# A change to a kernel

A Trainium2 kernel in Tile for eight cores. Each change is traced through the code before it is run; then its result is given, and at the end why.

## The inputs

From the reference program:

~~~python
kernel_name = 'mk_seq_postln_d1_jaxref_r8_26aad3'
_drawn_inputs = setup_float32
def setup_float32(seed: int=0):
    np.random.seed(seed)
    _w = jnp.asarray
    def _L0_attn_setup():
        import jax, jax.numpy as jnp
        import numpy as np
        import math
        NUM_HEADS = 8
        D_HEAD = 128
        DEPTH = 1
        LAMBDA_INIT = 0.8 - 0.6 * math.exp(-0.3 * DEPTH)
        EPS = 1e-05
        key = jax.random.key(0)
        ks = jax.random.split(key, 10)
        B, N, D = (2, 256, 128)
        s = 0.02
        return {'X': jax.random.normal(ks[0], (B, N, D), jnp.float32), 'Wq': jax.random.normal(ks[1], (2 * D_HEAD * NUM_HEADS, D), jnp.float32) * s, 'Wk': jax.random.normal(ks[2], (2 * D_HEAD * NUM_HEADS, D), jnp.float32) * s, 'Wv': jax.random.normal(ks[3], (2 * D_HEAD * NUM_HEADS, D), jnp.float32) * s, 'Wo': jax.random.normal(ks[4], (D, 2 * D_HEAD * NUM_HEADS), jnp.float32) * s, 'lambda_q1': jax.random.normal(ks[5], (NUM_HEADS, D_HEAD), jnp.float32) * 0.1, 'lambda_k1': jax.random.normal(ks[6], (NUM_HEADS, D_HEAD), jnp.float32) * 0.1, 'lambda_q2': jax.random.normal(ks[7], (NUM_HEADS, D_HEAD), jnp.float32) * 0.1, 'lambda_k2': jax.random.normal(ks[8], (NUM_HEADS, D_HEAD), jnp.float32) * 0.1, 'rms_scale': jnp.ones((2 * D_HEAD,), jnp.float32)}
    _L0_attn_in = _L0_attn_setup()
    def _L0_ffn_setup():
        import jax, jax.numpy as jnp
        import numpy as np
        NUM_EXPERTS = 8
        EXPERT_CAPACITY = 2.0
        key = jax.random.key(0)
        k1, k2, k3, k4 = jax.random.split(key, 4)
        B, T, C, H, E = (4, 512, 128, 512, NUM_EXPERTS)
        x = jax.random.normal(k1, (B, T, C), jnp.float32)
        gate_w = jax.random.normal(k2, (C, E), jnp.float32) * 0.02
        w1 = jax.random.normal(k3, (E, C, H), jnp.float32) * 0.02
        w2 = jax.random.normal(k4, (E, H, C), jnp.float32) * 0.02
        return {'x': x, 'gate_w': gate_w, 'w1': w1, 'w2': w2}
    _L0_ffn_in = _L0_ffn_setup()
    _d = {'L0_attn_X': _L0_attn_in['X'], 'L0_attn_Wq': _L0_attn_in['Wq'], 'L0_attn_Wk': _L0_attn_in['Wk'], 'L0_attn_Wv': _L0_attn_in['Wv'], 'L0_attn_Wo': _L0_attn_in['Wo'], 'L0_attn_lambda_q1': _L0_attn_in['lambda_q1'], 'L0_attn_lambda_k1': _L0_attn_in['lambda_k1'], 'L0_attn_lambda_q2': _L0_attn_in['lambda_q2'], 'L0_attn_lambda_k2': _L0_attn_in['lambda_k2'], 'L0_attn_rms_scale': _L0_attn_in['rms_scale'], 'L0_ffn_gate_w': _L0_ffn_in['gate_w'], 'L0_ffn_w1': _L0_ffn_in['w1'], 'L0_ffn_w2': _L0_ffn_in['w2']}
    _x0 = _d['L0_attn_X']
    _d['L0_attn_X'] = jax.random.normal(jax.random.fold_in(jax.random.key(0), 1), (2, 1024, 128), dtype=_x0.dtype)
    del _x0
    return _d
def setup_float32(seed=0):
    import zlib
    import numpy as np
    out = dict(_drawn_inputs(seed))
    spreads = {'L0_attn_rms_scale': (1.0, 0.2)}
    factors = {'L0_attn_lambda_k2': 3.025, 'L0_ffn_gate_w': 5.373, 'L0_ffn_w1': 4.805, 'L0_ffn_w2': 4.739}
    for name, (base, spread) in spreads.items():
        noise = np.random.default_rng([zlib.crc32(name.encode()), seed]).standard_normal(out[name].shape)
        drawn = base * np.exp(spread * noise) if base else spread * noise
        out[name] = jnp.asarray(drawn.astype(out[name].dtype))
    for name, factor in factors.items():
        out[name] = (out[name] * factor).astype(out[name].dtype)
    return out
def setup_inputs():
    return {k: jnp.asarray(v).astype(jnp.bfloat16) for k, v in setup_float32(0).items()}
~~~

## The kernel

This version passes the check below.

~~~python
import math
import concourse.bass as bass
from concourse import mybir
from concourse.libnrt import PhysicalAddress, get_dma_mask_from_physical, logical_to_physical_core_id
from concourse.masks import make_identity
F32 = mybir.dt.float32
F16 = mybir.dt.float16
BF = mybir.dt.bfloat16
ALU = mybir.AluOpType
ACTF = mybir.ActivationFunctionType
ENG = mybir.EngineType
LAMBDA_INIT = 0.8 - 0.6 * math.exp(-0.3)
SCALE = 1.0 / math.sqrt(128.0)
EPS = 1e-5
GROUP = [list(range(8))]
ROUNDS = 4
CAND = 32
S_MIN = 1.0
S_MAX = 32768.0
def input_shard_spec():
    return {"L0_attn_X": ("core_a", None, None)}
def kernel(tc, ins, outs):
    nc = tc.nc
    with tc.manual_schedule(engines={ENG.PE, ENG.Activation, ENG.DVE, ENG.Pool, ENG.SP}):
        kernel_body(tc, nc, ins, outs)
def kernel_body(tc, nc, ins, outs):
    X = ins["L0_attn_X"]
    out = outs[0]
    with tc.sbuf_pool(name="cst", bufs=1) as cst, tc.sbuf_pool(
        name="work", bufs=3
    ) as work, tc.psum_pool(name="pM", bufs=1) as pM:
        wqo = cst.tile([128, 2, 128], BF, name="wqo")
        wko = cst.tile([128, 2, 128], BF, name="wko")
        wvo = cst.tile([128, 2, 128], BF, name="wvo")
        woo = cst.tile([128, 128, 2], BF, name="woo")
        wq0 = cst.tile([128, 2, 128], BF, name="wq0")
        wk0 = cst.tile([128, 2, 128], BF, name="wk0")
        xk = cst.tile([128, 8, 128], BF, name="xk")
        w1 = cst.tile([128, 8, 512], BF, name="w1")
        w2 = cst.tile([128, 8, 4, 128], BF, name="w2")
        gw = cst.tile([128, 8], BF, name="gw")
        gs = cst.tile([128, 2], BF, name="gs")
        lam4 = cst.tile([8, 4, 128], BF, name="lam4")
        Wq, Wk, Wv, Wo = (ins["L0_attn_W" + c] for c in "qkvo")
        pairs = "(p j) d -> p j d"
        z = cst.tile([128, 2, 128], F32, name="z")
        warm = cst.tile([128, 512], BF, name="warm")
        idb = cst.tile([128, 128], BF, name="idb")
        nc.scalar.dma_start(out=xk[:], in_=X[0].rearrange("(p t) d -> p t d", t=8))
        pid_sp = nc.sync.partition_id()
        hrow = bass.ds(pid_sp * 256, 256)
        nc.scalar.dma_start(out=wq0[:], in_=Wq[0:256, :].rearrange(pairs, j=2))
        nc.scalar.dma_start(out=wk0[:], in_=Wk[0:256, :].rearrange(pairs, j=2))
        nc.vector.memset(warm[:], 0.0)
        make_identity(nc, idb[:])
        nc.scalar.preload_act_table_set("natural_log_exp_and_others")
        nc.sync.dma_start(out=wqo[:], in_=Wq[hrow, :].rearrange(pairs, j=2))
        nc.sync.dma_start(out=wko[:], in_=Wk[hrow, :].rearrange(pairs, j=2))
        nc.sync.dma_start(out=gw[:], in_=ins["L0_ffn_gate_w"][:, :])
        nc.sync.dma_start(out=gs[:], in_=ins["L0_attn_rms_scale"].rearrange("(p j) -> p j", j=2))
        nc.sync.dma_start(out=woo[:], in_=Wo[:, hrow].rearrange("d (p j) -> d p j", j=2))
        nc.sync.dma_start(out=wvo[:], in_=Wv[hrow, :].rearrange(pairs, j=2))
        for i, n in enumerate(("lambda_q1", "lambda_k1", "lambda_q2", "lambda_k2")):
            nc.sync.dma_start(out=lam4[:, i], in_=ins["L0_attn_" + n][:, :])
        idf = cst.tile([128, 128], F32, name="idf")
        idh = cst.tile([128, 128], F16, name="idh")
        idc = cst.tile([128, 136], F16, name="idc")
        onesf = cst.tile([128, 128], F32, name="onesf")
        onesb = cst.tile([128, 128], BF, name="onesb")
        onesh = cst.tile([128, 128], F16, name="onesh")
        mhalf = cst.tile([128, 2], F32, name="mhalf")
        epst = cst.tile([128, 1], F32, name="epst")
        xk1 = cst.tile([128, 8, 130], BF, name="xk1")
        nc.vector.memset(onesb[:], 1.0)
        nc.vector.memset(onesf[:], 1.0)
        nc.vector.memset(onesh[:], 1.0)
        nc.vector.memset(mhalf[:], -0.5)
        nc.vector.memset(epst[:], EPS)
        nc.vector.memset(xk1[:, :, 128:130], 1.0)
        ci = cst.tile([128, CAND], mybir.dt.int32, name="ci")
        cand = cst.tile([128, ROUNDS, CAND], F32, name="cand")
        step = cst.tile([128, ROUNDS, CAND], F32, name="step")
        candl = cst.tile([128, CAND + 1], F32, name="candl")
        stepl = [cst.tile([128, CAND + 1], F32, name="stepl%d" % b) for b in range(2)]
        nc.vector.tensor_copy(idf[:], idb[:])
        nc.vector.tensor_copy(idh[:, 0:128], idb[:])
        nc.vector.tensor_scalar(idc[:, 0:128], idb[:], -1.0 / 128, None, op0=ALU.add)
        nc.gpsimd.tensor_copy(xk1[:, 0:4, 0:128], xk[:, 0:4])
        nc.gpsimd.tensor_copy(xk1[:, 4:8, 0:128], xk[:, 4:8])
        allo = cst.tile([128, 2, 2, 4, 128], BF, name="allo")
        xoT = cst.tile([128, 256], BF, name="xoT")
        xT = cst.tile([128, 8, 128], BF, name="xT")
        M0 = cst.tile([128, 256], F16, name="M0")
        ownM = cst.tile([128, 256], F16, name="ownM")
        ownG = cst.tile([128, 264], F16, name="ownG")
        allM = cst.tile([128, 8, 256], F16, name="allM")
        allG = cst.tile([128, 8, 264], F16, name="allG")
        QT = cst.tile([128, 8, 512], F16, name="QT")
        nlam = cst.tile([128, 8], F32, name="nlam")
        acc = cst.tile([128, 2, 136], F32, name="acc")
        gsf = cst.tile([128, 2], F32, name="gsf")
        gwc = cst.tile([128, 8], F32, name="gwc")
        gwl = cst.tile([128, 8], F16, name="gwl")
        woT = cst.tile([128, 2, 136], F16, name="woT")
        rall = cst.tile([128, 8, 2, 2], F32, name="rall")
        okc = cst.tile([128, 1], F32, name="okc")
        flag = cst.tile([1, 1], mybir.dt.int32, name="flag")
        pid = nc.vector.partition_id()
        pid_pool = nc.gpsimd.partition_id()
        own_x = xk[:].rearrange("p (j c) d -> p j c d", j=2)[:, :, bass.ds(pid % 4, 1)].rearrange("p j o d -> p j (o d)")
        x1 = cst.tile([128, 2, 128], F32, name="x1")
        x1b = cst.tile([128, 2, 128], BF, name="x1b")
        x1lo = cst.tile([128, 2, 128], BF, name="x1lo")
        x1T = cst.tile([128, 256], BF, name="x1T")
        p = cst.tile([128, 2, 8], F32, name="p")
        pall = cst.tile([128, 8, 16], F32, name="pall")
        tall = cst.tile([128, 8, 2], F32, name="tall")
        wm = cst.tile([128, 2, 8], F32, name="wm")
        st = cst.tile([128, 2, 6], F32, name="st")
        mv = cst.tile([128, 2, 2], F32, name="mv")
        rstd = cst.tile([128, 2], F32, name="rstd")
        fin = cst.tile([128, 2, 128], BF, name="fin")
        def rstd_of(j):
            nc.scalar.activation(rstd[:, j : j + 1], mv[:, j, 1:2], ACTF.Ln, bias=epst[:])
            nc.scalar.activation(rstd[:, j : j + 1], rstd[:, j : j + 1], ACTF.Exp, scale=-0.5)
        mxn = cst.tile([128, 2], F32, name="mxn")
        gd = cst.tile([128, 2, 8], F32, name="gd")
        se = cst.tile([128, 2], F32, name="se")
        pe = cst.tile([128, 2, 8], F32, name="pe")
        def gate_max(j):
            nc.vector.tensor_reduce(mxn[:, j : j + 1], acc[:, j, 128:136], axis=mybir.AxisListType.X, op=ALU.max)
        def gate_sub(j):
            nc.vector.tensor_scalar(gd[:, j], acc[:, j, 128:136], mxn[:, j : j + 1], None, op0=ALU.subtract)
        def gate_exp(j):
            nc.scalar.activation(
                pe[:, j], gd[:, j], ACTF.Exp, scale=rstd[:, j : j + 1], accum_out=se[:, j : j + 1]
            )
        def x1b_of(j):
            nc.vector.tensor_scalar(x1b[:, j], acc[:, j, 0:128], rstd[:, j : j + 1], None, op0=ALU.mult)
        def x1T_of(j, t):
            nc.tensor.transpose(t[:], x1b[:, j], idb[:])
            nc.vector.tensor_copy(x1T[:, j * 128 : j * 128 + 128], t[:])
        def gate_p(j):
            nc.vector.reciprocal(se[:, j : j + 1], se[:, j : j + 1])
            nc.vector.tensor_scalar(p[:, j], pe[:, j], se[:, j : j + 1], None, op0=ALU.mult)
        ve = cst.tile([128, 1], F32, name="ve")
        vj = cst.tile([128, 128], F32, name="vj")
        gt = cst.tile([128, 8], F32, name="gt")
        gq = cst.tile([128, 8], F32, name="gq")
        def gate_half(j):
            nc.vector.tensor_scalar(
                gd[:, j], acc[:, j, 128:136], mxn[:, j : j + 1], 0.5, op0=ALU.subtract, op1=ALU.mult
            )
        def rstd_pool(j):
            nc.vector.tensor_tensor_reduce(
                out=vj[:], in0=acc[:, j, 0:128], in1=acc[:, j, 0:128], scale=1.0 / 128, scalar=EPS,
                op0=ALU.mult, op1=ALU.add, accum_out=ve[:],
            )
            nc.gpsimd.tensor_tensor(rstd[:, j : j + 1], ve[:], mhalf[:, 0:1], op=ALU.pow)
        def gate_tanh(j):
            nc.scalar.activation(gt[:], gd[:, j], ACTF.Tanh, scale=rstd[:, j : j + 1])
            nc.vector.tensor_scalar(gq[:], gt[:], -1.0, 1.0, op0=ALU.mult, op1=ALU.add)
            nc.vector.reciprocal(gq[:], gq[:])
            nc.vector.scalar_tensor_tensor(
                out=pe[:, j], in0=gt[:], scalar=1.0, in1=gq[:], op0=ALU.add, op1=ALU.mult, accum_out=se[:, j : j + 1]
            )
        EARLY = 8
        SOON = (1, 2, 3, 4, 0, 5)
        hps = {}
        hts = {}
        def f1_mm(e, j, half=None):
            if (e, j) not in hps:
                pool, tag = (pM, "mB") if (e, j) == (0, 0) else (py, "Y") if j == 0 and 4 <= e < 7 else (ph, "h")
                hps[e, j] = pool.tile([128, 4, 128], F32, tag=tag, name="h")
            for k in range(4) if half is None else (2 * half, 2 * half + 1):
                nc.tensor.matmul(
                    hps[e, j][:, k], lhsT=w1[:, e, bass.ds(k, 128, 4)], rhs=x1T[:, j * 128 : j * 128 + 128],
                    start=True, stop=True,
                )
        def f1_gelu(e, j):
            hts[e, j] = work.tile([128, 4, 128], BF, tag="hT", bufs=16, name="hT")
            nc.scalar.activation(hts[e, j][:], hps[e, j][:], ACTF.Gelu)
        def norm(rs, lam, us, js, P):
            t1 = {}
            for j in js:
                nc.vector.reciprocal(rs[:, j], us[j][:, :, 128])
            for j in js:
                t1[j] = work.tile([128, 128], F32, tag="t1%d" % j, name="t1")
                nc.vector.tensor_scalar(
                    t1[j][:], us[j][:, 1, 0:128], rs[:, j, 1:2], lam, op0=ALU.mult, op1=ALU.mult
                )
            for j in js:
                nc.vector.scalar_tensor_tensor(
                    out=P[:, j], in0=us[j][:, 0, 0:128], scalar=rs[:, j, 0:1], in1=t1[j][:],
                    op0=ALU.mult, op1=ALU.add,
                )
        def fmisc(shape, dt):
            v = hps[2, 0][:].rearrange("p k n -> p (k n)").bitcast(dt)
            if len(shape) == 2:
                return v[:, 0 : shape[1]]
            return v[:, 0 : shape[1] * shape[2]].rearrange("p (a b) -> p a b", a=shape[1])
        def safe_attention(x1p):
            with tc.sbuf_pool(name="fb", bufs=1) as fb:
                nc.scalar.preload_act_table_set("natural_log_exp_and_others")
                xTf = fb.tile([128, 8, 128], F32, name="xTf")
                xoTf = fb.tile([128, 256], F32, name="xoTf")
                nc.vector.tensor_copy(xTf[:], xT[:])
                nc.vector.tensor_copy(xoTf[:], xoT[:])
                t = fmisc([128, 2, 128], F32)
                for j in range(2):
                    nc.tensor.matmul(
                        t[:, j], lhsT=xoT[:, j * 128 : j * 128 + 128], rhs=idc[:, 0:128], start=True, stop=True
                    )
                nc.vector.tensor_copy(acc[:, :, 0:128], t)
                t = fmisc([128, 2, 8], F32)
                for j in range(2):
                    nc.tensor.matmul(
                        t[:, j], lhsT=xoTf[:, j * 128 : j * 128 + 128], rhs=gwc[:], start=True, stop=True
                    )
                nc.vector.tensor_copy(acc[:, :, 128:136], t[:])
                with tc.For_i(0, 8, 1) as h:
                    rows = bass.ds(h * 256, 256)
                    wq = fb.tile([128, 2, 128], BF, tag="wq", name="wq")
                    wk = fb.tile([128, 2, 128], BF, tag="wk", name="wk")
                    nc.sync.dma_start(out=wq[:], in_=Wq[rows, :].rearrange("(m p) d -> p m d", m=2))
                    nc.sync.dma_start(out=wk[:], in_=Wk[rows, :].rearrange("(m p) d -> p m d", m=2))
                    us = fb.tile([128, 2, 2, 129], F32, tag="us", name="us")
                    with tc.For_i(0, 2, 1) as m:
                        wqm = fb.tile([128, 128], BF, tag="wqm", name="wqm")
                        wkm = fb.tile([128, 128], BF, tag="wkm", name="wkm")
                        nc.vector.tensor_copy(wqm[:], wq[:, bass.ds(m, 1)].rearrange("p o d -> p (o d)"))
                        nc.vector.tensor_copy(wkm[:], wk[:, bass.ds(m, 1)].rearrange("p o d -> p (o d)"))
                        Mf = fb.tile([128, 128], F32, tag="Mf", name="Mf")
                        Qf = fb.tile([128, 128], F32, tag="Qf", name="Qf")
                        t = fmisc([128, 128], F32)
                        nc.tensor.matmul(t[:], lhsT=wqm[:], rhs=wkm[:], start=True, stop=True)
                        nc.vector.tensor_copy(Mf[:], t[:])
                        with tc.For_i(0, 2, 1) as j:
                            xj = fb.tile([128, 128], F32, tag="xj", name="xj")
                            nc.vector.tensor_copy(xj[:], xoTf[:, bass.ds(j * 128, 128)])
                            t = fmisc([128, 128], F32)
                            nc.tensor.matmul(t[:], lhsT=Mf[:], rhs=xj[:], start=True, stop=True)
                            nc.vector.tensor_copy(Qf[:], t[:])
                            s = [hps[k, 0][:].rearrange("p k n -> p (k n)") for k in (0, 3)]
                            for k in range(2):
                                nc.tensor.matmul(
                                    s[k], lhsT=Qf[:],
                                    rhs=xTf[:, 4 * k : 4 * k + 4].rearrange("p t q -> p (t q)"), start=True, stop=True,
                                )
                            mx2 = fb.tile([128, 2], F32, tag="mx2", name="mx2")
                            mx = fb.tile([128, 1], F32, tag="mx", name="mx")
                            e = fb.tile([128, 8, 128], F16, tag="e", name="fe")
                            eT = fb.tile([128, 8, 128], F16, tag="eT", name="feT")
                            for k in range(2):
                                nc.vector.tensor_reduce(mx2[:, k : k + 1], s[k], axis=mybir.AxisListType.X, op=ALU.max)
                            nc.vector.tensor_reduce(mx[:], mx2[:], axis=mybir.AxisListType.X, op=ALU.max)
                            nc.vector.tensor_scalar(mx[:], mx[:], -SCALE, None, op0=ALU.mult)
                            for k in range(2):
                                nc.scalar.activation(
                                    e[:, 4 * k : 4 * k + 4].rearrange("p t q -> p (t q)"), s[k], ACTF.Exp, scale=SCALE,
                                    bias=mx[:],
                                )
                            t = fmisc([128, 8, 128], F16)
                            for k in range(8):
                                nc.tensor.transpose(t[:, k], e[:, k], idh[:, 0:128])
                            nc.vector.tensor_copy(eT[:], t[:])
                            u = fmisc([128, 129], F32)
                            for k in range(8):
                                nc.tensor.matmul(
                                    u[:], lhsT=eT[:, k], rhs=xk1[:, k, 0:129], start=(k == 0), stop=(k == 7)
                                )
                            nc.vector.tensor_copy(us[:, bass.ds(j, 1), bass.ds(m, 1)].rearrange("p o m f -> p (o m f)"), u[:])
                    P = fb.tile([128, 2, 128], F16, tag="P", name="fP")
                    PT = fb.tile([128, 2, 128], F16, tag="PT", name="fPT")
                    ss = fb.tile([128, 2], F32, tag="ss", name="fss")
                    junk = fb.tile([128, 128], F32, tag="junk", name="fjunk")
                    rs = fb.tile([128, 2, 2], F32, tag="rs", name="frs")
                    lam = fb.tile([128, 1], F32, tag="lam", name="flam")
                    nc.vector.tensor_copy(lam[:], nlam[:, bass.ds(h, 1)])
                    norm(rs, lam[:], [us[:, j] for j in range(2)], (0, 1), P)
                    t = fmisc([128, 2, 128], F16)
                    for j in range(2):
                        nc.tensor.transpose(t[:, j], P[:, j], idh[:, 0:128])
                    nc.vector.tensor_copy(PT[:], t[:])
                    for j in range(2):
                        gn = fmisc([128, 264], F32)
                        nc.tensor.matmul(
                            gn[:], lhsT=PT[:, j], rhs=allG[:, bass.ds(h, 1)].rearrange("p o f -> p (o f)"),
                            start=True, stop=True,
                        )
                        nc.vector.tensor_tensor_reduce(
                            out=junk[:], in0=gn[:, 0:128], in1=P[:, j], scale=1.0 / 256, scalar=EPS,
                            op0=ALU.mult, op1=ALU.add, accum_out=ss[:, j : j + 1],
                        )
                        nc.scalar.activation(ss[:, j : j + 1], ss[:, j : j + 1], ACTF.Ln)
                        nc.scalar.activation(ss[:, j : j + 1], ss[:, j : j + 1], ACTF.Exp, scale=-0.5)
                        nc.vector.scalar_tensor_tensor(
                            out=acc[:, j], in0=gn[:, 128:264], scalar=ss[:, j : j + 1], in1=acc[:, j],
                            op0=ALU.mult, op1=ALU.add,
                        )
                for j in range(2):
                    nc.vector.bn_stats(st[:, j], acc[:, j, 0:128])
                    nc.vector.bn_aggr(mv[:, j], st[:, j])
                for j in range(2):
                    gate_max(j)
                    gate_sub(j)
                    rstd_of(j)
                    x1b_of(j)
                    gate_exp(j)
                    gate_p(j)
                    if j:
                        nc.tensor.transpose(x1p[:], x1b[:, j], idb[:])
                    else:
                        x1T_of(j, fmisc([128, 128], BF))
                nc.scalar.preload_act_table_set("gelu_and_others")
                for e in SOON:
                    for k in range(4):
                        nc.tensor.matmul(
                            hps[2, 0][:, k], lhsT=w1[:, e, bass.ds(k, 128, 4)], rhs=x1T[:, 0:128], start=True, stop=True
                        )
                    nc.scalar.activation(hts[e, 0][:], hps[2, 0][:], ACTF.Gelu)
                for e in range(EARLY):
                    if e not in SOON:
                        f1_mm(e, 0)
        def misc(shape, dt, tag="mA", name="misc"):
            return pM.tile(shape, dt, tag=tag, name=name)
        with tc.psum_pool(name="pS", bufs=3) as pS, tc.psum_pool(name="pU", bufs=3) as pU:
            def heat(n, cols=512):
                t = pU.tile([128, 512], F32, tag="U", name="heat") if cols == 256 else misc([128, 512], F32, "mA")
                for _ in range(n):
                    nc.tensor.matmul(t[:, 0:cols], lhsT=warm[:, 0:128], rhs=warm[:, 0:cols], start=True, stop=True)
            def maps(dst, wq, wk, ts):
                for j in range(2):
                    for m in range(2):
                        nc.tensor.matmul(
                            ts[m][:], lhsT=wq[m * 64 : m * 64 + 64, j], rhs=wk[m * 64 : m * 64 + 64, j],
                            start=(j == 0), stop=(j == 1),
                        )
                nc.scalar.copy(dst[:, 0:128], ts[0][:])
                nc.vector.tensor_copy(dst[:, 128:256], ts[1][:])
            def own_maps():
                maps(ownM, wqo, wko, [pU.tile([128, 128], F32, tag="U", name="pmap") for _ in range(2)])
            def own_gate():
                nc.vector.tensor_copy(gsf[:], gs[:])
                t = misc([128, 8], F32, tag="mB", name="pgm")
                nc.tensor.matmul(t[:], lhsT=onesb[:], rhs=gw[:], start=True, stop=True)
                nc.vector.scalar_tensor_tensor(
                    out=gwc[:], in0=t[:], scalar=-1.0 / 128, in1=gw[:], op0=ALU.mult, op1=ALU.add
                )
                nc.vector.tensor_copy(idc[:, 128:136], gwc[:])
            def own_wo():
                t = misc([128, 2, 136], F32, tag="mA", name="pwo")
                for j in range(2):
                    nc.tensor.matmul(t[:, j], lhsT=woo[:, :, j], rhs=idc[:], start=True, stop=True)
                for j in range(2):
                    nc.vector.tensor_scalar(
                        woT[:, j], t[:, j], gsf[:, j : j + 1], 1.0 - LAMBDA_INIT, op0=ALU.mult, op1=ALU.mult
                    )
            def own_gn():
                t = misc([128, 264], F32, tag="mB", name="pgn")
                for j in range(2):
                    nc.tensor.matmul(t[:, 0:128], lhsT=wvo[:, j], rhs=wvo[:, j], start=(j == 0), stop=(j == 1))
                for j in range(2):
                    nc.tensor.matmul(t[:, 128:264], lhsT=wvo[:, j], rhs=woT[:, j], start=(j == 0), stop=(j == 1))
                nc.vector.tensor_copy(ownG[:], t[:])
            pid_pe = nc.tensor.partition_id()
            heat(7, 256)
            tq = pS.tile([128, 2, 128], BF, tag="S", name="pxo")
            for j in range(2):
                nc.tensor.transpose(
                    tq[:, j], xk[:, bass.ds(pid_pe % 4 + 4 * j, 1), :].rearrange("p o d -> p (o d)"), idb[:]
                )
            nc.vector.tensor_copy(xoT[:], tq[:].rearrange("p j q -> p (j q)"))
            tk = [pS.tile([128, 4, 128], BF, tag="S", name="pxk") for _ in range(2)]
            def keys(k0):
                for k in (k0, k0 + 1):
                    nc.tensor.transpose(tk[k0 // 4][:, k % 4], xk[:, k], idb[:])
            keys(0)
            nc.scalar.copy(xT[:, 0:2], tk[0][:, 0:2])
            maps(M0, wq0, wk0, [misc([128, 128], F32, tag=tag, name="pmap") for tag in ("mA", "mB")])
            own_maps()
            def emit_q(h, src):
                if h == 0:
                    for m, eng in ((0, nc.vector.tensor_copy), (1, nc.scalar.copy)):
                        t = misc([128, 256], F32, tag="mA" if m == 0 else "mB", name="pq0")
                        nc.tensor.matmul(
                            t[:], lhsT=src[:, m * 128 : m * 128 + 128], rhs=xoT[:], start=True, stop=True
                        )
                        eng(QT[:, h, m * 256 : m * 256 + 256], t[:])
                    return
                t = pS.tile([128, 512], F32, tag="S", name="pq")
                for m in range(2):
                    nc.tensor.matmul(
                        t[:, m * 256 : m * 256 + 256], lhsT=src[:, m * 128 : m * 128 + 128], rhs=xoT[:],
                        start=True, stop=True,
                    )
                nc.vector.tensor_copy(QT[:, h], t[:])
            emit_q(0, M0)
            keys(2)
            nc.scalar.copy(xT[:, 2:4], tk[0][:, 2:4])
            keys(4)
            keys(6)
            nc.vector.tensor_copy(xT[:, 4:8], tk[1][:])
            ls = cst.tile([8, 2], F32, name="ls")
            le = cst.tile([8, 2], F32, name="le")
            def lam_a():
                pr = work.tile([8, 128], F32, name="pr")
                for i in range(2):
                    nc.vector.tensor_tensor_reduce(
                        out=pr[:], in0=lam4[:, 2 * i], in1=lam4[:, 2 * i + 1], scale=1.0, scalar=0.0,
                        op0=ALU.mult, op1=ALU.add, accum_out=ls[:, i : i + 1],
                    )
                nc.scalar.activation(le[:], ls[:], ACTF.Exp)
                nc.vector.tensor_tensor(gwl[:], gwc[:], idc[:, 128:136], op=ALU.subtract)
            def lam_b():
                nl8 = cst.tile([8, 1], F32, name="nl8")
                nc.vector.scalar_tensor_tensor(
                    out=nl8[:], in0=le[:, 1:2], scalar=-LAMBDA_INIT, in1=le[:, 0:1], op0=ALU.add, op1=ALU.subtract
                )
                dl = cst.tile([8, 8], F32, name="dl")
                nc.vector.tensor_scalar(dl[:], idf[0:8, 0:8], nl8[:], None, op0=ALU.mult)
                return dl
            def lam_c(dl):
                t = misc([128, 280], F32, name="plam")
                nc.tensor.matmul(t[:, 0:8], lhsT=onesf[0:8, :], rhs=dl[:], start=True, stop=True)
                for j in range(2):
                    xo = xoT[:, j * 128 : j * 128 + 128]
                    a = t[:, 8 + 136 * j : 144 + 136 * j]
                    nc.tensor.matmul(a, lhsT=xo, rhs=idc[:], start=True, stop=False, skip_group_check=True)
                    nc.tensor.matmul(a[:, 128:136], lhsT=xo, rhs=gwl[:], start=False, stop=True, skip_group_check=True)
                nc.vector.tensor_copy(nlam[:], t[:, 0:8])
                nc.vector.tensor_copy(acc[:].rearrange("p j f -> p (j f)"), t[:, 8:280])
            U = {}
            E = {}
            PP = {}
            def unit_of(i):
                j, r = divmod(i - 8, 28)
                return 1 + r // 4, j, r % 4
            def qk(i):
                s = pS.tile([128, 512], F32, tag="S", name="S")
                if i < 8:
                    nc.tensor.matmul(s[:], lhsT=xT[:, i], rhs=QT[:, 0], start=True, stop=True)
                else:
                    h, j, u = unit_of(i)
                    qv = QT[:, h].rearrange("p (m j q) -> p m j q", m=2, j=2)[:, :, j]
                    for k in range(2):
                        nc.tensor.matmul(
                            s[:, k * 256 : k * 256 + 256].rearrange("p (m q) -> p m q", m=2),
                            lhsT=xT[:, 2 * u + k], rhs=qv, start=True, stop=True,
                        )
                e = work.tile([128, 4, 128], F16, tag="E", bufs=8, name="E")
                nc.scalar.activation(e[:].rearrange("p a q -> p (a q)"), s[:], ACTF.Exp, scale=SCALE)
                E[i] = e
            def pv(i):
                if i < 8:
                    h, u = 0, i
                    todo = [(j, m, i, m * 2 + j) for j in range(2) for m in range(2)]
                else:
                    h, j, u = unit_of(i)
                    todo = [(j, m, 2 * u + k, k * 2 + m) for k in range(2) for m in range(2)]
                if u == 0:
                    for j in sorted({x[0] for x in todo}):
                        U[h, j] = pU.tile([128, 2, 129], F32, tag="U", name="U")
                e = E.pop(i)
                for j, m, k, a in todo:
                    nc.tensor.matmul(
                        U[h, j][:, m], lhsT=e[:, a], rhs=xk1[:, k, 0:129],
                        start=(k == 0 and m == 0), stop=(k == 7 and m == 1), skip_group_check=True,
                    )
            def u_norm(h, j):
                P = work.tile([128, 2, 128], F16, tag="P", name="P")
                norm(rall[:, h], nlam[:, h : h + 1], {j: U[h, j][:]}, (j,), P)
                PP[h, j] = [P[:, j]]
            def u_t(h, j, tag="mA", eng=nc.scalar.copy):
                tp = (py if tag == "Y" else pM).tile([128, 128], F16, tag=tag, name="tp")
                nc.tensor.transpose(tp[:], PP[h, j][0], idh[:, 0:128])
                PT = work.tile([128, 128], F16, tag="PT", name="PT")
                eng(PT[:], tp[:])
                PP[h, j].append(PT)
            def u_gn(h, j, tag="mB"):
                if (h, j) in ((0, 1), (5, 1)):
                    gn = pU.tile([128, 264], F32, tag="U", name="gn")
                elif tag == "Y":
                    gn = py.tile([128, 264], F32, tag="Y", name="gn")
                else:
                    gn = misc([128, 264], F32, tag=tag, name="gn")
                nc.tensor.matmul(gn[:], lhsT=PP[h, j][1][:], rhs=allG[:, h], start=True, stop=True)
                PP[h, j].append(gn)
            def u_ss(h, j, eng="pool"):
                eng = "act" if (h, j) == (5, 1) else eng
                P, PT, gn = PP[h, j]
                ss = work.tile([128, 1], F32, tag="ss", name="ss")
                junk = work.tile([128, 128], F32, tag="junk", name="junk")
                nc.vector.tensor_tensor_reduce(
                    out=junk[:], in0=gn[:, 0:128], in1=P, scale=1.0 / 256, scalar=EPS,
                    op0=ALU.mult, op1=ALU.add, accum_out=ss[:],
                )
                PP[h, j].append(ss)
                if eng == "pool":
                    u_r(h, j, eng)
            def u_r(h, j, eng="act"):
                ss = PP[h, j].pop()
                r = work.tile([128, 1], F32, tag="r", name="r")
                if eng == "pool":
                    nc.gpsimd.tensor_tensor(r[:], ss[:], mhalf[:, 0:1], op=ALU.pow)
                else:
                    nc.scalar.activation(r[:], ss[:], ACTF.Ln)
                    nc.scalar.activation(r[:], r[:], ACTF.Exp, scale=-0.5)
                PP[h, j].append(r)
            def u_acc(h, j):
                P, PT, gn, r = PP[h, j]
                nc.vector.scalar_tensor_tensor(
                    out=acc[:, j], in0=gn[:, 128:264], scalar=r[:], in1=acc[:, j], op0=ALU.mult, op1=ALU.add,
                )
            UNITS = [(0, 0), (0, 1)] + [(h, j) for j in range(2) for h in range(1, 8)]
            STAGES = {}
            def at(i, f, k):
                STAGES.setdefault(i, []).append((f, UNITS[k]))
            for k in range(16):
                e = 4 * k + 6
                n, t, g, a = e, e + 5, e + 7, e + 9
                if k < 2:
                    n, t, g, a = ((12, 14, 16, 19), (14, 18, 20, 22))[k]
                if k == 13:
                    t, g, a = 61, 63, 99
                for slot, fs in ((n, (u_norm,)), (t, (u_t,)), (g, (u_gn, u_ss)), (a, (u_acc,))):
                    if slot < 64:
                        for f in fs:
                            at(slot, f, k)
            NT = 64
            LAG = 3
            for i in range(NT):
                qk(i)
                if i == 1:
                    own_gate()
                if i == 2:
                    own_wo()
                if i == 4:
                    own_gn()
                    with tc.collective(replica_groups=GROUP, shared_outs=[allM[:], allG[:]], sems=2) as cc:
                        rm, rg = cc.sems
                        cc.remote_dma_broadcast_einops(allM[:], ownM[:], remote_sem=rm, repeat="R p f -> S p R f")
                        cc.remote_dma_broadcast_einops(allG[:], ownG[:], remote_sem=rg, repeat="R p f -> S p R f")
                        cc.wait_inc(rm, 16, acquire=[allM[:]])
                        cc.wait_inc(rg, 16, acquire=[allG[:]])
                    nc.gpsimd.iota(ci[:], [[1, CAND]], base=1, channel_multiplier=0)
                    for r in range(ROUNDS):
                        nc.gpsimd.tensor_scalar(cand[:, r], ci[:], float(CAND) ** -(r + 1), None, op0=ALU.mult)
                        nc.gpsimd.memset(step[:, r], float(CAND) ** -(r + 1))
                    nc.gpsimd.memset(candl[:, CAND:], -4.0)
                    nc.gpsimd.tensor_copy(candl[:, 0:CAND], cand[:, ROUNDS - 1])
                    for t in stepl:
                        nc.gpsimd.memset(t[:], float(CAND) ** -ROUNDS)
                    nc.gpsimd.memset(allo[:], 0.0)
                if i == 7:
                    lam_a()
                if i == 9:
                    dl = lam_b()
                if i == 11:
                    lam_c(dl)
                if i >= LAG:
                    pv(i - LAG)
                for f, (h, j) in STAGES.get(i, ()):
                    f(h, j)
                if i == 5:
                    emit_q(1, allM[:, 1])
                if i >= 9 and i % 4 == 1 and i < 33:
                    emit_q((i - 1) // 4, allM[:, (i - 1) // 4])
                if i == 48:
                    nc.vector.bn_stats(st[:, 0], acc[:, 0, 0:128])
                    gate_max(0)
                if i == 49:
                    nc.vector.bn_aggr(mv[:, 0], st[:, 0])
                    gate_sub(0)
                if i == 50:
                    rstd_of(0)
                if i == 51:
                    x1b_of(0)
                    gate_exp(0)
                if i == 53:
                    x1T_of(0, misc([128, 128], BF, tag="mA", name="x1p"))
                    gate_p(0)
                if i % 4 < 2 and i >= 36:
                    for _ in range(3):
                        nc.vector.memset(z[0:1, 0, 0:1], 0.0)
                if i == 12:
                    nc.vector.memset(w1[0:1, 0, 0:1], 0.0)
                    nc.vector.memset(w2[0:1, 0, 0, 0:1], 0.0)
                    nc.sync.dma_start(out=w1[:], in_=ins["L0_ffn_w1"].rearrange("e c h -> c e h"))
                    nc.sync.dma_start(out=w2[:], in_=ins["L0_ffn_w2"].rearrange("e (p k) c -> p e k c", k=4))
            pv(NT - 3)
            pv(NT - 2)
            pv(NT - 1)
            u_t(6, 1)
            nc.scalar.preload_act_table_set("gelu_and_others")
            u_r(5, 1, "pool")
            u_norm(7, 1)
            u_gn(6, 1)
        with tc.psum_pool(name="ph", bufs=3, reuse_waits="tile") as ph, tc.psum_pool(
            name="py", bufs=3, reuse_waits="tile"
        ) as py:
            f1_mm(1, 0)
            u_t(7, 1, "Y")
            f1_gelu(1, 0)
            u_ss(6, 1, "act")
            u_r(6, 1, "pool")
            u_acc(5, 1)
            f1_mm(2, 0)
            f1_gelu(2, 0)
            f1_mm(3, 0)
            f1_gelu(3, 0)
            u_gn(7, 1, "Y")
            f1_mm(4, 0)
            f1_gelu(4, 0)
            okr = work.tile([128, 32], F32, name="okr")
            rv = rall[:].rearrange("p h j m -> p (h j m)")
            nc.vector.tensor_scalar(okr[:], rv, 1.0 / S_MAX, None, op0=ALU.is_ge)
            nc.vector.scalar_tensor_tensor(
                out=okr[:], in0=rv, scalar=1.0 / S_MIN, in1=okr[:], op0=ALU.is_le, op1=ALU.mult, accum_out=okc[:]
            )
            okp = misc([1, 1], F32, tag="mA", name="okp")
            nc.tensor.matmul(okp[:], lhsT=okc[:], rhs=onesf[:, 0:1], start=True, stop=True)
            u_ss(7, 1, "act")
            u_r(7, 1, "pool")
            u_acc(6, 1)
            nc.vector.tensor_scalar(flag[:], okp[:], 128 * 32 - 0.5, None, op0=ALU.is_lt)
            u_acc(7, 1)
            f1_mm(0, 0)
            f1_gelu(0, 0)
            rstd_pool(1)
            gate_max(1)
            gate_half(1)
            unsafe = nc.values_load(flag[0:1, 0:1], min_val=0, max_val=1)
            f1_mm(5, 0)
            f1_gelu(5, 0)
            f1_mm(6, 0)
            f1_mm(7, 0)
            heat(3)
            x1b_of(1)
            gate_tanh(1)
            gate_p(1)
            x1p = misc([128, 128], BF, tag="mA", name="x1p")
            nc.tensor.transpose(x1p[:], x1b[:, 1], idb[:])
            with tc.If(unsafe > 0, preferred_fallthrough_block=True):
                safe_attention(x1p)
            nc.vector.tensor_copy(x1T[:, 128:256], x1p[:])
            with tc.collective(replica_groups=GROUP, shared_outs=[pall[:]], sems=1) as cc:
                (recv,) = cc.sems
                cc.remote_dma_broadcast_einops(
                    pall[:], p[:].rearrange("p j e -> p (j e)"), remote_sem=recv, repeat="R p f -> S p R f"
                )
                cc.wait_inc(recv, 16, acquire=[pall[:]])
            Y, YT = {}, {}
            TILES = (
                (((0, 0), (1, 0), (2, 0)), "Y"),
                (((3, 0), (4, 0)), "Y"),
                (((5, 0), (6, 0), (7, 0), (0, 1)), "Y"),
                (((1, 1), (2, 1), (3, 1), (4, 1)), "h"),
                (((5, 1), (6, 1), (7, 1)), "h"),
            )
            def f2(e, j, half):
                if (e, j) not in Y:
                    es, tag = next((es, tag) for es, tag in TILES if (e, j) in es)
                    pool = py if tag == "Y" else ph
                    t = pool.tile([128, len(es), 128], F32, tag=tag, name="Y")
                    for k, x in enumerate(es):
                        YT[x] = t[:, k:]
                        Y[x] = t[:, k]
                y = Y[e, j]
                for k in (2 * half, 2 * half + 1):
                    nc.tensor.matmul(y, lhsT=hts[e, j][:, k], rhs=w2[:, e, k], start=(k == 0), stop=(k == 3))
            resid = {}
            base = {}
            kks = {}
            cmps = {}
            later = {}
            def probs(b, i):
                return pall[:].rearrange("p r (j e) -> p (r j) e", j=2)[:, 8 * b : 8 * b + 8, bass.ds(i, 1)]
            def search_cmp(r, b):
                n = CAND + (r + 1 == ROUNDS)
                cmp = cmps[b] = work.tile([128, 8, n], F16, tag="cmp%d%d" % (b, n), name="cmp")
                cd = (cand[:, r] if n == CAND else candl[:]).unsqueeze(1).to_broadcast([128, 8, n])
                if r < 2:
                    v = probs(b, pid).to_broadcast([128, 8, n])
                else:
                    v = resid[b][:].unsqueeze(2).to_broadcast([128, 8, n])
                if r == 0:
                    nc.vector.tensor_tensor(cmp[:], v, cd, op=ALU.is_ge)
                    return
                k = kks[b]
                o = 1 - b
                if o in later:
                    ro, ko = later.pop(o)
                    new = work.tile([128, 8], F32, tag="resid%d" % o, name="resid")
                    old = probs(o, pid).rearrange("p k o -> p (k o)") if ro == 1 else resid[o][:]
                    nc.vector.tensor_scalar(new[:], old, ko[:], None, op0=ALU.subtract)
                    resid[o] = new
                nc.vector.scalar_tensor_tensor(
                    out=cmp[:], in0=v, scalar=k[:], in1=cd, op0=ALU.subtract, op1=ALU.is_ge
                )
                if r + 1 < ROUNDS:
                    later[b] = (r, k)
                if r == 1:
                    base[b] = k
                else:
                    ks = work.tile([128, 1], F32, tag="ks%d" % b, name="ks") if r + 1 < ROUNDS else stepl[b][:, CAND:]
                    nc.gpsimd.tensor_tensor(ks[:], k[:], base[b][:], op=ALU.add)
                    base[b] = ks
            def search_cnt(r, b):
                cmp = cmps[b]
                last = r + 1 == ROUNDS
                n = CAND + last
                cnt = misc([128, n], F32, "m" + "AB"[b])[:]
                for k in range(8):
                    nc.tensor.matmul(cnt, lhsT=onesh[:], rhs=cmp[:, k], start=(k == 0), stop=(k == 7))
                kk = kks[b] = None if last else work.tile([128, 1], F32, tag="kk%d" % b, bufs=ROUNDS, name="kk")
                cj = work.tile([128, n], F32, tag="cj%d" % n, name="cj")
                nc.vector.scalar_tensor_tensor(
                    out=cj[:], in0=cnt, scalar=255.5, in1=stepl[b][:] if last else step[:, r], op0=ALU.is_ge,
                    op1=ALU.mult, accum_out=thr2[:, b : b + 1] if last else kk[:],
                )
            thr2 = cst.tile([128, 2], F32, name="thr2")
            def thresholds():
                with tc.collective(replica_groups=GROUP, shared_outs=[tall[:]], sems=1) as cc:
                    (recv,) = cc.sems
                    cc.remote_dma_broadcast_einops(tall[:], thr2[:], remote_sem=recv, repeat="R p f -> S p R f")
                    cc.wait_inc(recv, 16, acquire=[tall[:]])
            def weights():
                tv = tall[:, :, bass.ds(pid // 4, 1)].rearrange("p e o -> p o e").to_broadcast([128, 2, 8])
                nc.vector.tensor_tensor(wm[:], p[:], tv, op=ALU.is_ge)
                nc.vector.tensor_tensor(wm[:], wm[:], p[:], op=ALU.mult)
            st2 = work.tile([128, 2, 6], F32, tag="st", name="st2")
            mv2 = work.tile([128, 2, 2], F32, tag="mv", name="mv2")
            rstd2 = work.tile([128, 2], F32, name="rstd2")
            zp, YW, begun = {}, {}, set()
            def weigh(j, es, eng):
                if j not in zp:
                    zp[j] = misc([128, 128], F32, "m" + "AB"[j])
                yw = work.tile([128, len(es), 128], BF, tag="yw", bufs=6, name="yw")
                for k, e in enumerate(es):
                    YW[e, j] = yw[:, k]
                if eng == "act":
                    for k, e in enumerate(es):
                        nc.scalar.activation(yw[:, k], Y[e, j], ACTF.Copy, scale=wm[:, j, e : e + 1])
                else:
                    nc.vector.tensor_tensor(
                        yw[:], YT[es[0], j][:, 0 : len(es)],
                        wm[:, j, es[0] : es[0] + len(es)].unsqueeze(2).to_broadcast([128, len(es), 128]), op=ALU.mult,
                    )
            def add_up(j, terms, last=False):
                for i, t in enumerate(terms):
                    nc.tensor.matmul(
                        zp[j][:], lhsT=idb[:], rhs=t, start=(j not in begun),
                        stop=(last and i == len(terms) - 1), skip_group_check=True,
                    )
                    begun.add(j)
            def ln_stats(j):
                nc.vector.bn_stats(st2[:, j], zp[j][:])
                nc.vector.bn_aggr(mv2[:, j], st2[:, j])
            def ln_rstd(j):
                nc.scalar.activation(
                    rstd2[:, j : j + 1], mv2[:, j, 1:2], ACTF.Abs_reciprocal_sqrt, bias=epst[:]
                )
            def ln_out(j):
                nc.vector.tensor_scalar(
                    fin[:, j], zp[j][:], mv2[:, j, 0:1], rstd2[:, j : j + 1], op0=ALU.subtract, op1=ALU.mult
                )
            for j in range(2):
                nc.gpsimd.tensor_scalar(x1[:, j], acc[:, j, 0:128], rstd[:, j : j + 1], None, op0=ALU.mult)
                nc.gpsimd.tensor_tensor(x1lo[:, j], x1[:, j], x1b[:, j], op=ALU.subtract)
            search_cmp(0, 0)
            search_cmp(0, 1)
            for e in range(EARLY):
                if e not in SOON:
                    f1_gelu(e, 0)
            n1, n2, n3 = 2 * EARLY, 0, 0
            for c in "yyyyyyyyyyyyffcfffcfffcffycffycffycffycycyyyyyyyyyyyyyyy":
                if c == "f":
                    f1_mm(n1 // 2 % 8, n1 // 16, n1 % 2)
                    if n1 % 2:
                        f1_gelu(n1 // 2 % 8, n1 // 16)
                    n1 += 1
                elif c == "c":
                    r, b = divmod(n3, 2)
                    search_cnt(r, b)
                    n3 += 1
                    if r + 1 < ROUNDS:
                        search_cmp(r + 1, b)
                    if n3 == 2 * ROUNDS:
                        thresholds()
                elif c == "y":
                    j, e = divmod(n2 // 2, 8)
                    f2(e, j, n2 % 2)
                    n2 += 1
            nc.scalar.preload_act_table_set("abs_reciprocal_sqrt_and_small")
            weights()
            weigh(0, (0, 1, 2), "dve")
            weigh(0, (5, 6, 7), "act")
            weigh(0, (3, 4), "dve")
            weigh(1, (0,), "act")
            weigh(1, (1, 2, 3, 4), "dve")
            weigh(1, (5, 6, 7), "act")
            for j in range(2):
                add_up(j, (x1b[:, j], x1lo[:, j]))
            add_up(0, [YW[e, 0] for e in (0, 1, 2, 5, 6, 7, 3, 4)], True)
            add_up(1, [YW[e, 1] for e in range(8)], True)
            nc.vector.bn_stats(st2[:, 0], zp[0][:])
            nc.vector.bn_aggr(mv2[:, 0], st2[:, 0])
            ln_rstd(0)
            nc.vector.bn_stats(st2[:, 1], zp[1][:])
            ln_out(0)
            nc.vector.bn_aggr(mv2[:, 1], st2[:, 1])
            ln_rstd(1)
            ln_out(1)
        parts = [(j, slice(0, 128)) for j in range(2)]
        with tc.collective(replica_groups=GROUP, shared_outs=[allo[:]], sems=len(parts)) as cc:
            for arm in tc.SwitchCoreId([ENG.Pool]):
                rank = arm.logical % 8
                chip = [
                    PhysicalAddress.from_phys(
                        logical_to_physical_core_id(arm.logical - rank + r, arm.node_id_4), node_id=arm.node_id_4
                    )
                    for r in range(8)
                ]
                masks = [get_dma_mask_from_physical(c.phys, chip[0].phys) for c in chip]
                for (j, part), sem in zip(parts, cc.sems):
                    cc.remote_dma(
                        allo[part, rank // 4, j, rank % 4], fin[part, j], remote_sem=sem, pid=chip[0].pnc,
                        routing_id=chip[0].rid, dma_engine_mask=masks[rank],
                    )
                if rank == 0:
                    for (j, part), sem in zip(parts, cc.sems):
                        cc.wait_inc(sem, sum(bin(m).count("1") for m in masks), acquire=[allo[part, :, j]])
        rows = out.rearrange("b (p j c) d -> p b j (c d)", j=2, c=4)
        for i, (j, part) in enumerate(parts):
            eng = nc.scalar if i % 2 else nc.sync
            eng.dma_start(out=rows[part, :, j], in_=allo[part, :, j].rearrange("p b c d -> p b (c d)"))
~~~

## The check

Each version is built for the chip and then run in the instruction-level simulator with its race detector on. The run must end, and the outputs must be finite and agree with the reference within bounds. A version can fail by a data race, a semaphore race, a deadlock, NaN or inf, wrong values, a read of memory that it has not written, or a refusal by the build. The simulator fills memory that was never written with NaN and refuses most reads of bytes that still belong to an earlier tile. Tile gives a tile its slot at its first write; tiles of one tag take their slots in the order in which the code first writes them, while other ready work may be reordered; a deadlock over slots is found when the kernel is built.

## Change 1, to the kernel above

~~~diff
--- before.py
+++ after.py
@@ -600,9 +600,9 @@
             name="py", bufs=3, reuse_waits="tile"
         ) as py:
             f1_mm(1, 0)
-            u_t(7, 1, "Y")
+            u_ss(6, 1, "act")
+            u_t(7, 1, "Y", nc.vector.tensor_copy)
             f1_gelu(1, 0)
-            u_ss(6, 1, "act")
             u_r(6, 1, "pool")
             u_acc(5, 1)
             f1_mm(2, 0)
@@ -632,12 +632,12 @@
             gate_half(1)
             unsafe = nc.values_load(flag[0:1, 0:1], min_val=0, max_val=1)
             f1_mm(5, 0)
-            f1_gelu(5, 0)
             f1_mm(6, 0)
             f1_mm(7, 0)
             heat(3)
             x1b_of(1)
             gate_tanh(1)
+            f1_gelu(5, 0)
             gate_p(1)
             x1p = misc([128, 128], BF, tag="mA", name="x1p")
             nc.tensor.transpose(x1p[:], x1b[:, 1], idb[:])
~~~

### Trace

1. Hunk one moves `u_ss(6, 1, "act")` (DVE reduce; tags "ss" and "junk"; gn(6,1) in `pM` mB) ahead of `u_t(7, 1, "Y", ...)`. It also changes the PSUM copy in that `u_t` from ACT to DVE (`py` tag "Y", work tag "PT"). Hunk two moves `f1_gelu(5, 0)` (ACT, reads `hps[5,0]` in `py`, writes a "hT" tile) from before `f1_mm(6, 0)` to after `gate_tanh(1)`.

2. Python state for hunk one. `P, PT, gn = PP[h, j]` needs exactly three entries in PP[6,1]. Before the pools close, `u_norm`, `u_t(6, 1)` and `u_gn(6, 1)` have appended P, PT and gn. "act" leaves ss in the list for `u_r(6, 1, "pool")`, which pops it and appends r; `u_acc(6, 1)` then unpacks four. PP[7,1] holds P from `u_norm(7, 1)`. Closed.

3. Legality of the new copy. `tp` is F16 [128,128] in PSUM and PT is F16 in SBUF. The Trainium skill's PSUM page lets VectorE read any dtype at an element-aligned address; the narrow-write rule concerns writes into PSUM only. The values match the ACT copy. The later `u_gn(7, 1, "Y")` reads this same PT tile, so its dependency moves to DVE. Closed.

4. Can DVE now block itself? Its order is `u_norm(7,1)`, the `u_ss(6,1)` reduce, the tp copy, then `u_acc(5, 1)`. The copy waits for the PE transpose, which follows `f1_mm(1, 0)`. If the transpose needs a bank still held by gn(5,1), it would wait for `u_acc(5, 1)`, which is behind the copy: a cycle. gn(5,1) does sit in `pU` and is read after that pool closes, so slots need counting.

5. `pU` first writes: heat #0, own maps #1 and #2, U(0,0) #3, U(0,1) #4, U(1,0) #5 at i=11, U(2,0) #6 at 15, U(3,0) #7 at 19, gn(0,1) #8 at 20. U(4,0) to U(7,0) are #9 to #12; U(1,1) is #13 at 39, on to U(6,1) #18 at 59. At i=63 `pv(60)` writes U(7,1) #19, then the stage `u_gn` writes gn(5,1) #20. With three rotating slots, #18 is slot 0, #19 slot 1, #20 slot 2.

6. `py` has three one-bank slots in place of `pU`: tp is #0 (slot 0), gn(7,1) #1, h(4,0) #2. Slot 0 last held U(6,1), read by `u_norm(6,1)` at i=62, ahead on DVE. Only h(4,0) meets gn(5,1), and `f1_mm(4, 0)` is on PE after the transpose, so it waits for `u_acc(5, 1)` without holding the copy. Under lowest-free allocation, U(6,1) and U(7,1) share slot 0 and gn(5,1) takes slot 1, so tp still avoids it. The allocator's exact choice is not printed; this leaves a small doubt.

7. Other inputs to the copy: `f1_mm(1, 0)` takes `ph` slot 0, over an old S bank released by its Exp; x1T column block 0 came at i=53 and w1 from the DMA at i=12. gn(6,1) needs the ACT copy of `u_t(6, 1)`, issued before the table preload. None needs a later DVE instruction. PT(7,1) reuses PT(4,1)'s slot, last read by the gn matmul at i=61.

8. Hunk two, slots. "Y" continues h(5,0) #3 in slot 0 after the tp copy, and h(6,0) #4 in slot 1 after `u_acc(7, 1)`. h(7,0) is "h" #3, after `f1_gelu(1, 0)`. Does any PE work before the moved gelu need h(5,0) released? No: heat and x1p use mA. The next user of slot 0 is the Y tile for (3,0),(4,0), emitted after the If. The "hT" write order remains 1,2,3,4,0,5,6,7.

9. Hunk two, ACT order: gelu(0,0), Tanh, gelu(5,0). Tanh waits for `gd` (DVE) and `rstd` (Pool), neither needing gelu(5,0). `hts[5, 0]` is first written before the If, so `safe_attention`, with 5 in SOON, overwrites an existing tile. The back end loads tables as needed per the ScalarE page, and gelus 6 and 7 already follow Tanh, so results hold.

10. Ranking: the riskiest access is tp's transpose into `py` slot 0 while DVE waits on it; the order `u_norm(6,1)` before the copy, with gn(5,1) in another slot, closes it. Nothing else remains open, so the forecast is a pass, with a slot deadlock as the residual risk.

Verdict before the run: it passes the check (chance of passing: 87 in 100).

### Result

The version deadlocked.

~~~text
concourse.bass_interp.DeadlockException: Deadlock detected!
Core 0, ins I-1245, BassTilePoolBoundary (release boundary of pool pU) from kernel.py::327 deadlocked waiting for instruction I-1269, InstTensorScalarPtr from kernel.py::512 to complete in instruction I-1245
Core 0, ins I-1245, BassTilePoolBoundary (release boundary of pool pU) from kernel.py::327 deadlocked waiting for instruction I-3381, BassTileRelease from test.py::541 to start in instruction I-1245
Core 0, ins I-1250, BassTilePoolBoundary (alloc boundary of pool py) from kernel.py::599 deadlocked waiting for instruction I-1245, BassTilePoolBoundary (release boundary of pool pU) from kernel.py::327 to start in instruction I-1250
Core 0, ins I-1262, InstMatmult from kernel.py::476 deadlocked waiting for instruction I-1250, BassTilePoolBoundary (alloc boundary of pool py) from kernel.py::599 to complete in instruction I-1262
Core 0, ins I-1264, InstTensorCopy from kernel.py::478 deadlocked waiting for instruction I-1250, BassTilePoolBoundary (alloc boundary of pool py) from kernel.py::599 to complete in instruction I-1264
Core 0, ins I-1264, InstTensorCopy from kernel.py::478 deadlocked waiting for instruction I-1262, InstMatmult from kernel.py::476 to complete in instruction I-1264
Core 0, ins I-1269, InstTensorScalarPtr from kernel.py::512 deadlocked waiting for instruction I-1264, InstTensorCopy from kernel.py::478 to start in instruction I-1269
Core 0, ins I-1271, InstMatmult from kernel.py::176 deadlocked waiting for instruction I-1262, InstMatmult from kernel.py::476 to start in instruction I-1271
Core 0, ins I-1272, InstMatmult from kernel.py::176 deadlocked waiting for instruction I-1271, InstMatmult from 
~~~

## Trying a fix

The deadlock is a cycle of three waits. `py`'s alloc boundary I-1250 waits for `pU`'s release boundary I-1245, which waits for I-1269, the `scalar_tensor_tensor` of `u_acc(5, 1)`, last reader of gn(5,1) in `pU`. I-1269 stands behind I-1264, the PSUM copy in `u_t(7, 1, "Y", nc.vector.tensor_copy)`, in DVE order. The copy needs the transpose I-1262, and both wait for I-1250. Step 4 raised this cycle; steps 5 and 6 dismissed it by slot, but here the wait is for the whole pool. The line that set it off is that `u_t`: with the copy on ACT, DVE could reach `u_acc(5, 1)`. A repair must put the last DVE read of a `pU` tile ahead of the copy. Moving `u_acc(5, 1)` does so and keeps the copy on DVE. The message is cut in its last line.

~~~diff
--- before.py
+++ after.py
@@ -602,8 +602,8 @@
             f1_mm(1, 0)
             u_ss(6, 1, "act")
+            u_acc(5, 1)
             u_t(7, 1, "Y", nc.vector.tensor_copy)
             f1_gelu(1, 0)
             u_r(6, 1, "pool")
-            u_acc(5, 1)
             f1_mm(2, 0)
             f1_gelu(2, 0)
~~~

DVE now runs `u_norm(7, 1)`, the reduce of `u_ss(6, 1, "act")`, `u_acc(5, 1)`, then the copy. The accumulation needs only r from `u_r(5, 1, "pool")`, issued earlier, and gn(5,1), so `pU` can close before DVE waits for the transpose. The sums into `acc` keep their order, and no tile's write order changes. The remaining risk is a second wait hidden behind this one, such as the moved `f1_gelu(5, 0)`; its slots and inputs show no cycle. Chance of passing: 93 in 100.

The patched version passed the check.

The build now orders everything and the run passes, which confirms the ring and that moving `u_acc(5, 1)` opens it; the patched version was not run on a chip. The patch cures the fault and keeps both hunks. It gives up the old place of that accumulation behind the copy. "A repair must put the last DVE read" is too strong: an ACT copy would also open the ring, but would undo that line. The ring has four waits, not three: I-1250 for I-1245, I-1245 for I-1269, I-1269 for I-1264, and I-1264 for I-1250, directly and through I-1262. "needs only r" and gn(5,1) leaves out `acc`, which the accumulation also reads; its last write, by `u_acc(4, 1)`, is earlier on DVE. Hunk two was not tested alone.

## Why change 1 failed

The deciding rule comes from the message: the first `py` tile waits behind a boundary for which all of `pU` must be released, despite `reuse_waits="tile"`. The release from test.py::541 that the message also names is likely that of gn(5,1).

In the passing kernel the default `nc.scalar.copy` put the wait for the transpose on ACT, so DVE reached `u_acc(5, 1)` and `pU` was released.

On a chip. The build stops while the instructions are being ordered, so no program exists and nothing reaches a chip.

The trace in hindsight. Step 4 stated the right cycle, but made it depend on one bank: "so slots need counting". Step 6 then closed it with "tp still avoids it". The count of first writes in step 5 recounts correctly (gn(5,1) is #20), yet it answers the wrong question. That a `py` slot waits only for the `pU` slot beneath it was assumed, perhaps from `reuse_waits="tile"`; no printed line says so across two pools. Step 6's doubt was about the allocator's choice of slot, not about the boundary. Its "Only h(4,0) meets gn(5,1)" is false for the same reason: tp waits for the last read of gn(5,1) too, whatever its slot.

The printed order was enough to flag the danger: `py` opens after `pU` closes, gn(5,1) still has one read to come there, and that last reader stood behind a DVE copy fed from `py`. Step 10 repeats the error. Step 7's "over an old S bank released by its Exp" rests on the same slot-by-slot assumption, harmlessly here, since the patched version passes with that line's order unchanged.

To carry over. When an instruction that waits, directly or through others, for the first tile of a newly opened pool comes to stand earlier on an in-order engine, or on another one, check whether that engine still has, later in its queue, the last use of any tile of the closed pool whose space is reused. Do not clear this by counting slots unless the hand-over between pools is known to go slot by slot.
